# A change to a kernel

A Trainium2 kernel in raw Bass. Each change is traced through the code before it is run; then its result is given, and at the end why.

## The inputs

From the reference program:

~~~python
kernel_name = 'mk_adj_ffn_d1_adj_r2_3ab2ab'
~~~

The reference program's inputs, by name, type and shape:

~~~text
x: float32 [1354, 256]
adj: float32 [1354, 1354]
L0_gnn_weight: float32 [256, 256]
L0_gnn_bias: float32 [256]
L0_ffn_router_w: float32 [256, 8]
L0_ffn_router_b: float32 [8]
L0_ffn_w1: float32 [8, 256, 512]
L0_ffn_b1: float32 [8, 512]
L0_ffn_wg: float32 [8, 512, 512]
L0_ffn_bg: float32 [8, 512]
L0_ffn_wv: float32 [8, 512, 512]
L0_ffn_bv: float32 [8, 512]
L0_ffn_w2: float32 [8, 512, 256]
L0_ffn_b2: float32 [8, 256]
~~~

## The kernel

This version passes the check below. Parts that the changes do not touch are left out, as marked.

~~~python
from contextlib import ExitStack
import concourse.bass as bass
from concourse import mybir
F32 = mybir.dt.float32
F16 = mybir.dt.float16
I32 = mybir.dt.int32
U32 = mybir.dt.uint32
ALU = mybir.AluOpType
ACT = mybir.ActivationFunctionType
AX = mybir.AxisListType.X
EPS = 1e-5
P = 128
S_ADJ = 1024.0
S_W = 64.0
S_X = 2.0
def gnn_moe(nc, x, adj, gnn_w, gnn_b, router_w, router_b, w1, b1, wg, bg, wv, bv, w2, b2, out, rows_dram):
    N, D = x.shape
    E, _, H = w1.shape
    NT = -(-N // P)
    KD, KH = D // P, H // P
    ROW = D + E
    MAXT = (2 * N + E * P) // P
    LIN = MAXT + NT + 3
    C_W1, C_WG, C_WV, C_W2 = 0, KD * H, KD * H + KH * H, KD * H + 2 * KH * H
    C_END = C_W2 + KH * D
    HALF = C_WV
    PIECE = 1024
    assert C_END == 2 * HALF and HALF % PIECE == 0
    PIECES = C_END // PIECE
    CONV0 = 1
    SH = S_X * S_W
    SV = SH * S_W
    H_SB = 4.0 * S_X * S_W
    D_SC = S_ADJ ** -0.5
    OUT_STORES = 16 * NT
    X_PARTS = [(0, 4), (4, N // P)]
    LN_PARTS = [(0, 4), (4, NT)]
    def rows(t):
        return min(P, N - t * P)
    ctx = ExitStack()
    with ctx:
        def sb(name, shape, dt=F32):
            return ctx.enter_context(nc.sbuf_tensor(name, shape, dt))
        def sem(name):
            return ctx.enter_context(nc.semaphore(name))
        bank = [ctx.enter_context(nc.psum_tensor(f"bank{i}", [P, 512], F32)) for i in range(8)]
        ident = sb("ident", [P, P])
        before = sb("before", [P, P], F16)
        ones = sb("ones", [P, P], F16)
        iota_p = sb("iota_p", [P, P], F16)
        iota_s = sb("iota_s", [P, E * NT], F16)
        iota_e = sb("iota_e", [P, 2, E])
        token1 = sb("token1", [P, NT])
# ... lines 54 to 58 left out
        x_sb = sb("x_sb", [P, NT, D])
# ... lines 60 to 73 left out
        mv = sb("mv", [P, NT, 2])
        var1 = sb("var1", [P, NT])
        rstd1 = sb("rstd1", [P, NT])
        xn1 = sb("xn1", [P, 2, D])
        xnT1 = sb("xnT1", [P, 2, KD, NT * P], F16)
        h_sb = sb("h_sb", [P, NT, D])
        h_hi = sb("h_hi", [P, NT, D], F16)
# ... lines 81 to 86 left out
        mv2 = sb("mv2", [P, 2, 2])
        rstd2 = sb("rstd2", [P, 2])
        row = sb("row", [P, 4, ROW])
# ... lines 90 to 110 left out
        tiles_below = sb("tiles_below", [1, E, E])
        first = sb("first", [1, E])
        skip = sb("skip", [1, E - 1])
        passed = xn1[0:1].rearrange("p s d -> p (s d)")[:, 0:LIN * (E - 1)].rearrange("p (t e) -> p t e", e=E - 1)
        column = sb("column", [1, LIN])
        follows = sb("follows", [1, E // 2])
        parts = sb("parts", [1, E // 2])
# ... lines 118 to 122 left out
        dst = sb("dst", [P, E * NT], U32)
        dst_of = sb("dst_of", [P, LIN], U32)
# ... lines 125 to 128 left out
        gates = sb("gates", [P, LIN, E])
        y_out = sb("y_out", [P, D])
        arena = adj_split[:, 0].rearrange("p t n -> p (t n)")
        used = [0]
        def view(n, dt=F16):
            w = n * (2 if dt == F32 else 1)
            v = arena[:, used[0]:used[0] + w]
            used[0] += w
            return v.bitcast(F32) if dt == F32 else v
        xT_hi = view(KD * P).rearrange("p (k n) -> p k n", k=KD)
        xT_lo = view(KD * P).rearrange("p (k n) -> p k n", k=KD)
        hT_hi = view(KH * P).rearrange("p (k n) -> p k n", k=KH)
        hT_lo = view(KH * P).rearrange("p (k n) -> p k n", k=KH)
        silu = view(KH * P, F32).rearrange("p (k n) -> p k n", k=KH)
        gated = view(KH * P, F32).rearrange("p (k n) -> p k n", k=KH)
        y_sb = view(D, F32)
        landing = view(ROW, F32)
        xg = view(ROW, F32)
        gT_hi = view(KH * P).rearrange("p (k n) -> p k n", k=KH)
        gT_lo = view(KH * P).rearrange("p (k n) -> p k n", k=KH)
        x_in = [sem(f"x_in{n}") for n in range(3)]
# ... lines 150 to 154 left out
        row_out = [sem(f"row_out{s}") for s in range(4)]
        out_written = sem("out_written")
        summed = sem("summed")
        consts = sem("consts")
# ... lines 159 to 181 left out
        var_ready = sem("var_ready")
        rstd2_ready = sem("rstd2_ready")
        xn2_ready = sem("xn2_ready")
        xT2_psum = sem("xT2_psum")
        xT2_ready = sem("xT2_ready")
        score_psum = sem("score_psum")
        negm_ready = sem("negm_ready")
# ... lines 189 to 195 left out
        table_ready = sem("table_ready")
        src_ready = sem("src_ready")
        dst_ready = sem("dst_ready")
        w_zero = sem("w_zero")
# ... lines 200 to 202 left out
        first_copied = sem("first_copied")
        src_copied = sem("src_copied")
        dst_kept = sem("dst_kept")
        dst_copied = sem("dst_copied")
        gathered = sem("gathered")
        xg_ready = sem("xg_ready")
        xT_psum = sem("xT_psum")
        xhi_ready = sem("xhi_ready")
        x_ready = sem("x_ready")
        hid_psum = sem("hid_psum")
        hid_hi = sem("hid_hi")
# ... lines 214 to 221 left out
        y_ready = sem("y_ready")
        zero_ready = sem("zero_ready")
        block = ctx.enter_context(nc.Block())
        def expert_columns(buf, slot):
            v = buf[:, slot]
            return (v[:, C_W1:C_WG].rearrange("p (k n) -> p k n", k=KD), v[:, C_WG:C_WV].rearrange("p (k n) -> p k n", k=KH),
                    v[:, C_WV:C_W2].rearrange("p (k n) -> p k n", k=KH), v[:, C_W2:C_END].rearrange("p (k n) -> p k n", k=KH))
        def tiles_in_all(eng):
            return eng.value_load(table[0:1, E // 2:E // 2 + 1], min_val=E, max_val=MAXT)
        def expert_pair(eng, pair):
            word = eng.value_load(table[0:1, bass.ds(pair, 1)], min_val=0, max_val=(1 << 15) - 1)
            def field(value, least, most):
                return nc.s_assert_within(value, least, most, skip_runtime_bounds_check_because="the word was packed from such values")
            t0 = field(word & 63, 0, MAXT)
            n0 = field((word >> 6) & 15, 1, NT)
            n1 = field((word >> 10) & 15, 1, NT)
            t1 = nc.s_assert_within(t0 + n0, 1, MAXT, skip_runtime_bounds_check_because="all tiles together are MAXT at most")
            return [(0, 2 * pair, (2 * pair + (E - 1)) % E, t0, n0, t0 + 2),
                    (1, 2 * pair + 1, 2 * pair, t1, n1, (t1 + 2) * (word >> 14))]
# ... lines 241 to 251 left out
            def load_weights(e, g):
                if g == 0:
                    parts = ((w1, C_W1, C_WG), (wg, C_WG, C_WV))
                else:
                    parts = ((wv, C_WV, C_W2), (w2, C_W2, C_END))
                for src, a, b in parts:
                    v = src[bass.ds(e, 1)].rearrange("e (k p) n -> p (e k) n", p=P)
                    sp.dma_start(stage[:, a:b].rearrange("p (k n) -> p k n", k=v.shape[1]), v).then_inc(stage_in[g], 16)
# ... lines 260 to 278 left out
        def _(pool):
# ... lines 280 to 287 left out
            pool.iota(spare[:], [[1, 1]], base=N + 1, channel_multiplier=1, allow_small_or_imprecise_dtypes=True).then_inc(consts, 1)
            pool.memset(below[:], 1.0).then_inc(consts, 1)
            pool.memset(follows[:], float(1 << 14)).then_inc(consts, 1)
            pool.iota(tile_no[:], [[1, LIN]], base=0, channel_multiplier=0, allow_small_or_imprecise_dtypes=True).then_inc(consts, 1)
            pool.wait_ge(consts, 12)
            pool.affine_select(out=ident[:], in_=ident[:], compare_op=ALU.not_equal, fill=1.0, base=0,
                               pattern=[[-1, P]], channel_multiplier=1).then_inc(consts, 1)
            pool.affine_select(out=before[:], in_=ones[:], compare_op=ALU.is_gt, fill=0.0, base=0,
                               pattern=[[1, P]], channel_multiplier=-1).then_inc(consts, 1)
            pool.affine_select(out=below[:], in_=below[:], compare_op=ALU.is_gt, fill=0.0, base=0,
                               pattern=[[1, E], [-1, E]], channel_multiplier=0).then_inc(consts, 1)
            pool.memset(follows[:, E // 2 - 1:E // 2], 0.0).then_inc(consts, 1)
            for n, (a, b) in enumerate(LN_PARTS):
                pool.wait_ge(mv_ready, n + 1)
                pool.tensor_tensor(rstd1[:, a:b], var1[:, a:b], minus_half[:, a:b], ALU.pow).then_inc(rstd1_ready, 1)
                pool.wait_ge(rstd1_ready, n + 1)
                for t in range(a, b):
                    r = rows(t)
                    if t >= 2:
                        pool.wait_ge(xT1_psum, t - 1)
                    pool.tensor_scalar(xn1[0:r, t % 2, :], x_sb[0:r, t, :], mv[0:r, t, 0:1], rstd1[0:r, t:t + 1],
                                       ALU.subtract, ALU.mult).then_inc(xn1_ready, 1)
            for w in (w_hi, w_lo):
                pool.memset(w[:, 1, C_W2:C_END].bitcast(F32), 0.0).then_inc(w_zero, 1)
            pool.memset(gates[:, 0, :], 0.0).then_inc(w_zero, 1)
            pool.iota(dst_of[:, 0:1], [[1, 1]], base=N, channel_multiplier=1).then_inc(w_zero, 1)
            pool.wait_ge(zero_ready, 1)
            pool.dma_start(out[N:N + P, :], y_out[:]).then_inc(summed, 16)
# ... lines 316 to 318 left out
            def add_bias(t):
                r = rows(t)
                pool.tensor_tensor(x_sb[0:r, t, :], x_sb[0:r, t, :], gnn_b_sb[0:r, :], ALU.add).then_inc(xb_ready, 1)
# ... lines 322 to 338 left out
                                                 w_hi[:, 0, b:b + PIECE // 2], ALU.subtract)
                    if (a + PIECE) % HALF == 0:
                        ins.then_inc(w_ready, 1)
            def gather(to):
                pool.indirect_dma_start(out=to, out_offset=None, in_=rows_dram,
                                        in_offset=bass.IndirectOffsetOnAxis(ap=src_i[:, 0:1], axis=0)).then_inc(gathered, 16)
            def gather_column(c, copied, tile, count):
                pool.tensor_copy(src_i[:], src[:, bass.ds(c, 1)]).then_inc(copied, 1)
                pool.tensor_copy(dst_of[:, bass.ds(tile + 1, 1)], dst[:, bass.ds(c, 1)]).then_inc(dst_kept, 1)
                pool.wait_ge(table_ready, 1)
                pool.wait_ge(copied, count)
                gather(landing)
            def add_rows(tile1):
                pool.wait_ge(y_ready, tile1 + 1)
                pool.wait_ge(summed, 16 * tile1 + 16)
                pool.tensor_copy(dst_i[:], dst_of[:, bass.ds(tile1, 1)]).then_inc(dst_copied, 1)
                pool.wait_ge(table_ready, 1)
                pool.wait_ge(dst_copied, tile1 + 1)
                pool.indirect_dma_start(out=out, out_offset=bass.IndirectOffsetOnAxis(ap=dst_i[:, 0:1], axis=0),
                                        in_=y_out[:], in_offset=None, compute_op=ALU.add).then_inc(summed, 16)
            for s in range(4):
                pool.wait_ge(row_out[s], 16 * len(range(s, NT, 4)))
            pool.wait_ge(src_ready, 1)
            gather(xg)
            pool.wait_ge(dst_ready, 1)
            pool.tensor_copy(dst_of[:, 1:2], dst[:, 0:1]).then_inc(dst_kept, 1)
            pool.wait_ge(table_ready, 2)
            total = tiles_in_all(pool)
            c1 = pool.value_load(columns[0:1, 1:2], min_val=0, max_val=E * NT - 1)
            pool.wait_ge(gathered, 16)
            pool.tensor_copy(gates[:, 1, :], xg[:, D:ROW])
            gather_column(c1, first_copied, 1, 1)
            pool.wait_ge(w_zero, 4)
            pool.wait_ge(out_written, OUT_STORES)
            with pool.Fori(0, total) as i:
                left, kept = i + 1, i + 2
                pool.wait_ge(dst_kept, left)
                pool.wait_ge(gathered, 16 * i + 32)
                c = pool.value_load(columns[0:1, bass.ds(kept, 1)], min_val=0, max_val=E * NT - 1)
                pool.wait_ge(table_ready, 1)
                pool.wait_ge(xT_psum, left)
                pool.tensor_copy(xg[:, 0:D], landing[:, 0:D])
                pool.tensor_copy(gates[:, bass.ds(kept, 1), :], landing[:, D:ROW].unsqueeze(1)).then_inc(xg_ready, 1)
                pool.wait_ge(xg_ready, left)
                gather_column(c, src_copied, kept, left)
                add_rows(i)
            pool.wait_ge(dst_kept, total + 1)
            add_rows(total)
            pool.wait_ge(summed, 16 * total + 32)
            pool.wait_ge(gathered, 16 * total + 32)
        @block.scalar
        def _(act):
# ... lines 391 to 394 left out
            for n, b in enumerate((b1, bg, bv)):
                act.dma_start(bias_rows[n * E * KH:(n + 1) * E * KH, :], b.rearrange("e (k p) -> (e k) p", p=P)).then_inc(small_in, 16)
            act.wait_ge(gnn_w_in, 16)
            act.wait_ge(consts, 16)
            act.activation(gnn_w_hi[:], gnn_w_sb[:], ACT.Copy, scale=S_W).then_inc(gnn_w_scaled, 1)
            def adj_hi(j):
                r = rows(j)
                act.wait_ge(adj_in[j % 4], 16 * (j // 4 + 1))
                act.activation(adj_split[0:r, 0, j, :], adj_stage[j % 4][0:r, :], ACT.Copy, scale=S_ADJ).then_inc(adj_hi_ready, 1)
            def h_copy(t):
                r = rows(t)
                act.wait_ge(h_psum, t + 1)
                act.activation(h_sb[0:r, t, :], bank[t % 2][0:r, 0:D], ACT.Copy, scale=H_SB / SH).then_inc(h_ready, 1)
            def xT1_copy(t):
                r = rows(t)
                act.wait_ge(xT1_psum, t + 1)
                act.activation(xnT1[:, 0, :, t * P:t * P + r],
                               bank[2 + t % 2][:, 0:KD * P].rearrange("p (k n) -> p k n", k=KD)[:, :, 0:r],
                               ACT.Copy, scale=S_X).then_inc(xT1_hi, 1)
# ... lines 414 to 428 left out
            def weights_hi(slot, g, piece):
                a = g * HALF + piece * PIECE
                return act.activation(w_hi[:, slot, a:a + PIECE], stage[:, a:a + PIECE], ACT.Copy, scale=S_W)
            def xT2_copy(t):
                r, s = rows(t), t % 2
                act.wait_ge(xT2_psum, t + 1)
                act.activation(xnT2[:, s, :, 0:r], bank[2][:, 0:KD * P].rearrange("p (k n) -> p k n", k=KD)[:, :, 0:r],
                               ACT.Copy).then_inc(xT2_ready, 1)
            def exps(t):
                r, s = rows(t), t % 2
                act.wait_ge(negm_ready, t + 1)
                act.activation(ex[0:r, s, :], sc[0:r, s, :], ACT.Exp, bias=neg_m[0:r, s:s + 1],
                               accum_out=esum[0:r, s:s + 1]).then_inc(exp_ready, 1)
            for t in range(NT + 1):
                if t >= 1:
                    xT2_copy(t - 1)
                if CONV0 <= t < CONV0 + PIECES:
                    g, piece = divmod(t - CONV0, PIECES // 2)
                    a = (t - CONV0) * PIECE
                    if piece == 0:
                        act.wait_ge(stage_in[g], 32)
                    weights_hi(0, g, piece)
                    act.activation(stage[:, a:a + PIECE], stage[:, a:a + PIECE], ACT.Copy, scale=S_W).then_inc(w_hi_ready, 1)
                if t >= 1:
                    exps(t - 1)
            def x_hi(i):
                act.wait_ge(xT_psum, i + 1)
                act.activation(xT_hi, bank[7][:, 0:KD * P].rearrange("p (k n) -> p k n", k=KD), ACT.Copy,
                               scale=S_X).then_inc(xhi_ready, 1)
            def weights_hi_group(e, slot, g):
                act.wait_ge(stage_in[g], 32 * e + 64)
                for piece in range(HALF // PIECE):
                    weights_hi(slot, g, piece).then_inc(w_hi_ready, 1)
            def scaled_y(i, e):
                act.wait_ge(table_ready, 1)
                act.wait_ge(y_sb_ready, i + 1)
                act.wait_ge(summed, 16 * i + 16)
                act.activation(y_out[:], y_sb, ACT.Copy, scale=gates[:, bass.ds(i, 1), bass.ds(e, 1)]).then_inc(y_ready, 1)
            def hidden(i, slot):
                for half in range(2):
                    act.wait_ge(hid_psum, 2 * i + (half + 1))
                    for m in (2 * half, 2 * half + 1):
                        ins = act.activation(hT_hi[:, m, :], bank[half][:, (m % 2) * P:(m % 2 + 1) * P], ACT.Identity,
                                             bias=bias_of[:, slot, 0, m:m + 1])
                    ins.then_inc(hid_hi, 1)
                x_hi(i + 1)
            def gated_units(i, slot):
                for f in range(KH + 1):
                    if f < KH:
                        act.wait_ge(gv_psum, KH * i + (f + 1))
                        act.activation(silu[:, f, :], bank[2 + f][:, 0:P], ACT.Silu, scale=1.0 / SV,
                                       bias=bias_of[:, slot, 1, f:f + 1]).then_inc(silu_ready, 1)
                    if f >= 1:
                        act.wait_ge(gated_f32, KH * i + f)
                        act.activation(gT_hi[:, f - 1, :], gated[:, f - 1, :], ACT.Copy,
                                       scale=1.0 / SV).then_inc(gated_hi, 1)
            act.activation(warm[:], eps[:, 0:1], ACT.Silu)
            act.wait_ge(table_ready, 1)
            x_hi(0)
            with act.Fori(0, E // 2) as pair:
                for slot, e, e_before, t0, n, split_by in expert_pair(act, pair):
                    hidden(t0, slot)
# ... lines 491 to 508 left out
        def _(dve):
            links = [0]
            def mark(ins):
                links[0] += 1
                ins.then_inc(chain, 1)
                return links[0]
            def after(marked):
                dve.wait_ge(chain, marked)
# ... lines 517 to 538 left out
            def xT1_lo(t):
                r = rows(t)
                dve.wait_ge(xT1_hi, t + 1)
                dve.scalar_tensor_tensor(out=xnT1[:, 1, :, t * P:t * P + r],
                                         in0=bank[2 + t % 2][:, 0:KD * P].rearrange("p (k n) -> p k n", k=KD)[:, :, 0:r],
                                         scalar=S_X, in1=xnT1[:, 0, :, t * P:t * P + r],
                                         op0=ALU.mult, op1=ALU.subtract).then_inc(xT1_ready, 1)
# ... lines 546 to 570 left out
            def weights_lo(slot, g, piece):
                a = g * HALF + piece * PIECE
                return dve.scalar_tensor_tensor(out=w_lo[:, slot, a:a + PIECE], in0=stage[:, a:a + PIECE], scalar=S_W,
                                                in1=w_hi[:, slot, a:a + PIECE], op0=ALU.mult, op1=ALU.subtract)
            def residual(t):
                r, s = rows(t), t % 2
                dve.wait_ge(agg_psum, t + 1)
                dve.wait_ge(xb_ready, t + 1)
                dve.scalar_tensor_tensor(out=x_sb[0:r, t, :], in0=bank[s][0:r, 0:D], scalar=dinv_out[0:r, t:t + 1],
                                         in1=x_sb[0:r, t, :], op0=ALU.mult, op1=ALU.add).then_inc(x1_ready, 1)
            def normalise(t):
                r, s = rows(t), t % 2
                dve.wait_ge(rstd2_ready, t + 1)
                if t >= 4:
                    dve.wait_ge(row_out[t % 4], 16 * (t // 4))
                dve.tensor_scalar(row[0:r, t % 4, 0:D], x_sb[0:r, t, :], mv2[0:r, s, 0:1], rstd2[0:r, s:s + 1],
                                  ALU.subtract, ALU.mult).then_inc(xn2_ready, 1)
            def token_tiles(n, c, p):
                rc, sc_, rp, sp_ = rows(max(c, 0)), c % 2, rows(max(p, 0)), p % 2
# ... lines 590 to 649 left out
                    ins.then_inc(at_ready, 1)
                if c >= 0:
                    after(c6)
                    dve.scalar_tensor_tensor(out=row[0:rc, c % 4, D:ROW], in0=ex[0:rc, sc_, :], scalar=erec[0:rc, sc_:sc_ + 1],
                                             in1=mask[0:rc, c, :], op0=ALU.mult, op1=ALU.mult).then_inc(gate_ready, 1)
            dve.wait_ge(small_in, SMALL)
            dve.wait_ge(consts, 16)
            for t in range(NT):
                token_tiles(t, t - 1, t - 2)
            token_tiles(None, NT - 1, NT - 2)
# ... lines 660 to 693 left out
            a1 = mark(dve.tensor_tensor(column[:], column[:], tile_no[:], ALU.add))
            after(a1)
            dve.tensor_scalar(columns[:], column[:], float(E * NT - 1), None, ALU.min).then_inc(table_ready, 1)
            def x_lo(i):
                dve.wait_ge(xhi_ready, i + 1)
                dve.scalar_tensor_tensor(out=xT_lo, in0=bank[7][:, 0:KD * P].rearrange("p (k n) -> p k n", k=KD), scalar=S_X,
                                         in1=xT_hi, op0=ALU.mult, op1=ALU.subtract).then_inc(x_ready, 1)
            def weights_lo_group(e, slot, g):
                n = HALF // PIECE
                if g == 0:
                    after_e = nc.s_assert_within(e + 1, 1, E - 1, skip_runtime_bounds_check_because="it runs where an expert follows")
                    dve.tensor_copy(bias_of[:, slot], biases[:, :, bass.ds(after_e, 1), :].rearrange("p b e k -> p b (e k)"))
                for piece in range(n):
                    dve.wait_ge(w_hi_ready, 2 * n * e + (2 * n + g * n + piece + 1))
                    ins = weights_lo(slot, g, piece)
                ins.then_inc(w_ready, 1)
            def finish_y(i, e):
                dve.wait_ge(y_psum, i + 1)
                dve.scalar_tensor_tensor(out=y_sb, in0=bank[6][:, 0:D], scalar=1.0 / S_W,
                                         in1=b2_sb[:, bass.ds(e, 1), :].rearrange("p e d -> p (e d)"),
                                         op0=ALU.mult, op1=ALU.add).then_inc(y_sb_ready, 1)
            def hidden(i, slot, e_before):
                for half in range(2):
                    dve.wait_ge(hid_hi, 2 * i + (half + 1))
                    for m in (2 * half, 2 * half + 1):
                        ins = dve.scalar_tensor_tensor(out=hT_lo[:, m, :], in0=bank[half][:, (m % 2) * P:(m % 2 + 1) * P],
                                                       scalar=bias_of[:, slot, 0, m:m + 1], in1=hT_hi[:, m, :],
                                                       op0=ALU.add, op1=ALU.subtract)
                    ins.then_inc(hid_ready, 1)
                x_lo(i + 1)
                finish_y(i, e_before)
            def gated_units(i, slot):
                for f in range(KH + 1):
                    if f < KH:
                        dve.wait_ge(silu_ready, KH * i + (f + 1))
                        dve.scalar_tensor_tensor(out=gated[:, f, :], in0=bank[2 + f][:, P:2 * P], scalar=bias_of[:, slot, 2, f:f + 1],
                                                 in1=silu[:, f, :], op0=ALU.add, op1=ALU.mult).then_inc(gated_f32, 1)
                    if f >= 1:
                        dve.wait_ge(gated_hi, KH * i + f)
                        dve.scalar_tensor_tensor(out=gT_lo[:, f - 1, :], in0=gated[:, f - 1, :], scalar=1.0 / SV,
                                                 in1=gT_hi[:, f - 1, :], op0=ALU.mult, op1=ALU.subtract).then_inc(gated_ready, 1)
            x_lo(0)
            dve.wait_ge(b2_in, 16)
            with dve.Fori(0, E // 2) as pair:
                for slot, e, e_before, t0, n, split_by in expert_pair(dve, pair):
# ... lines 739 to 755 left out
        def _(pe):
            def three(o, a_hi, a_lo, b_hi, b_lo, start, stop):
                pe.matmul(o, a_hi, b_hi, start=start, stop=False, skip_group_check=True)
                pe.matmul(o, a_hi, b_lo, start=False, stop=False, skip_group_check=True)
                return pe.matmul(o, a_lo, b_hi, start=False, stop=stop, skip_group_check=True)
            pe.wait_ge(consts, 16)
            def xT1(t):
                r = rows(t)
                pe.wait_ge(xn1_ready, t + 1)
                if t >= 2:
                    pe.wait_ge(xT1_ready, t - 1)
                for k in range(KD):
                    ins = pe.transpose(bank[2 + t % 2][:, k * P:k * P + r], xn1[0:r, t % 2, k * P:(k + 1) * P], ident[0:r, 0:r])
                ins.then_inc(xT1_psum, 1)
            def h_rows(t):
                r = rows(t)
                pe.wait_ge(xT1_ready, t + 1)
                if t == 0:
                    pe.wait_ge(dve_consts, 1)
                if t >= 2:
                    pe.wait_ge(h_ready, t - 1)
                for k in range(KD):
                    ins = three(bank[t % 2][0:r, 0:D], xnT1[:, 0, k, t * P:t * P + r], xnT1[:, 1, k, t * P:t * P + r],
                                gnn_w_hi[:, k, :], gnn_w_lo[:, k, :], k == 0, k == KD - 1)
                ins.then_inc(h_psum, 1)
            def degrees(j):
                rj = rows(j)
                pe.wait_ge(adj_ready, j + 1)
                for t in range(NT):
                    r = rows(t)
                    for part in range(2):
                        ins = pe.matmul(bank[6][0:r, t:t + 1], adj_split[0:rj, part, j, t * P:t * P + r], ones[0:rj, 0:1],
                                        start=(j == 0 and t == 0 and part == 0), stop=(j == NT - 1 and part == 1), skip_group_check=True)
                return ins
# ... lines 790 to 815 left out
            def xT2(t):
                r, s = rows(t), t % 2
                pe.wait_ge(xn2_ready, t + 1)
                if t >= 1:
                    pe.wait_ge(xT2_ready, t)
                for k in range(KD):
                    ins = pe.transpose(bank[2][:, k * P:k * P + r], row[0:r, t % 4, k * P:(k + 1) * P], ident[0:r, 0:r])
                ins.then_inc(xT2_psum, 1)
            def score(t):
                r, s = rows(t), t % 2
                pe.wait_ge(xT2_ready, t + 1)
                if t >= 1:
                    pe.wait_ge(negm_ready, t)
                for k in range(KD):
                    ins = pe.matmul(bank[3][0:r, 0:E], xnT2[:, s, k, 0:r], router_w_sb[:, k, :], start=(k == 0), stop=(k == KD - 1))
                ins.then_inc(score_psum, 1)
            def ranks(t):
                r = rows(t)
                pe.wait_ge(mask_ready, t + 1)
                if t >= 1:
                    pe.wait_ge(at_ready, t)
                pe.matmul(bank[4][0:r, 0:E], before[0:r, 0:r], mask[0:r, t, :], start=True, stop=False)
                pe.matmul(bank[4][0:r, 0:E], ones[:, 0:r], seen[:, t, :], start=False, stop=True).then_inc(rank_psum, 1)
            def listing(t):
                r, s = rows(t), t % 2
                pe.wait_ge(at_ready, t + 1)
                for k in range(2):
                    ins = pe.matmul(bank[5][:, 0:E * NT], at_p[0:r, s, k, :], at_c[0:r, s, k, :],
                                    start=(t == 0 and k == 0), stop=(t == NT - 1 and k == 1), skip_group_check=True)
                ins.then_inc(list_psum, 1)
            def routing(t):
                score(t - 1)
                if t >= 2:
                    ranks(t - 2)
                if t >= 3:
                    listing(t - 3)
# ... lines 852 to 856 left out
            listing(NT - 2)
            listing(NT - 1)
            pe.matmul(bank[4][:, 0:E], ones[:, :], seen[:, NT, :], start=True, stop=True).then_inc(count_psum, 1)
            def xT(i, rows_there):
                pe.wait_ge(*rows_there)
                for k in range(KD):
                    ins = pe.transpose(bank[7][:, k * P:(k + 1) * P], xg[:, k * P:(k + 1) * P], ident[:, :])
                ins.then_inc(xT_psum, 1)
            pe.wait_ge(bias_ready, 1)
            pe.wait_ge(w_zero, 4)
            xT(0, (gathered, 16))
            pe.wait_ge(table_ready, 1)
            def output_layer(i, slot):
                w2_h, w2_l = expert_columns(w_hi, slot)[3], expert_columns(w_lo, slot)[3]
                for f in range(KH):
                    pe.wait_ge(gated_ready, KH * i + (f + 1))
                    ins = three(bank[6][:, 0:D], gT_hi[:, f, :], gT_lo[:, f, :], w2_h[:, f, :], w2_l[:, f, :],
                                f == 0, f == KH - 1)
                ins.then_inc(y_psum, 1)
            def expert_tile(i, e, slot, slot_before):
                w1_h, wg_h, wv_h, _ = expert_columns(w_hi, slot)
                w1_l, wg_l, wv_l, _ = expert_columns(w_lo, slot)
                pe.wait_ge(w_ready, 2 * e + 2)
                pe.wait_ge(x_ready, i + 1)
                for half in range(2):
                    for m in (2 * half, 2 * half + 1):
                        for k in range(KD):
                            c = slice(m * P, (m + 1) * P)
                            ins = three(bank[half][:, (m % 2) * P:(m % 2 + 1) * P], w1_h[:, k, c], w1_l[:, k, c],
                                        xT_hi[:, k, :], xT_lo[:, k, :], m % 2 == 0 and k == 0, k == KD - 1)
                    ins.then_inc(hid_psum, 1)
                xT(i + 1, (xg_ready, i + 1))
                output_layer(i, slot_before)
                def gate_value(f, k):
                    c = slice(f * P, (f + 1) * P)
                    three(bank[2 + f][:, 0:P], wg_h[:, k, c], wg_l[:, k, c], hT_hi[:, k, :], hT_lo[:, k, :], k == 0, k == KH - 1)
                    return three(bank[2 + f][:, P:2 * P], wv_h[:, k, c], wv_l[:, k, c], hT_hi[:, k, :], hT_lo[:, k, :],
                                 False, k == KH - 1)
# ... lines 895 to 911 left out
SMALL = 16 * 6
_INS = ["x", "adj", "L0_gnn_weight", "L0_gnn_bias", "L0_ffn_router_w", "L0_ffn_router_b", "L0_ffn_w1", "L0_ffn_b1",
        "L0_ffn_wg", "L0_ffn_bg", "L0_ffn_wv", "L0_ffn_bv", "L0_ffn_w2", "L0_ffn_b2"]
def kernel(**inputs):
# ... lines 916 to 921 left out
    for name in _INS:
        a = _np.ascontiguousarray(inputs[name])
        arrays[f"in_{name}"] = a
        args.append(nc.dram_tensor(f"in_{name}", a.shape, _mybir.dt.from_np(a.dtype), kind="ExternalInput").ap())
    n, d = inputs["x"].shape
    e = inputs["L0_ffn_b1"].shape[0]
    args.append(nc.dram_tensor("out", (n + P, d), _mybir.dt.float32, kind="ExternalOutput").ap())
    args.append(nc.dram_tensor("rows", (n, d + e), _mybir.dt.float32, kind="Internal").ap())
# ... lines 930 to 933 left out
~~~

## The check

Each version is built for the chip and then run in the instruction-level simulator with its race detector on. The run must end, and the outputs must be finite and agree with the reference within bounds. A version can fail by a data race, a semaphore race, a deadlock, NaN or inf, wrong values, a read of memory that it has not written, or a refusal by the build. The simulator fills memory that was never written with NaN and refuses most reads of bytes that still belong to an earlier tile. The race detector takes semaphore waits and drains, with what follows from them, as order. Queue order serves between TensorE's matmuls and transposes, except in the row-tile case below; on another engine it does not order a compute instruction's write after an earlier compute instruction's read, whatever the distance. It also counts as data races, when nothing orders them, two engines on one PSUM bank and 32-partition quadrant, reads included; two matmuls from different row tiles of one tiling mode into one bank and quadrant; and two Pool instructions in which different Q7 cores both read or both write the same 16 partitions, the cores being counted from each operand's start partition. A wait on an engine's compute instruction covers its earlier compute instructions. Most reads of SBUF or PSUM bytes last written under another tensor's name are refused, padding included.

## Change 1, to the kernel above

~~~diff
--- before.py
+++ after.py
@@ -12,7 +12,7 @@
 P = 128
 S_ADJ = 1024.0
 S_W = 64.0
-S_X = 2.0
+S_X = 1.0
 def gnn_moe(nc, x, adj, gnn_w, gnn_b, router_w, router_b, w1, b1, wg, bg, wv, bv, w2, b2, out, rows_dram):
     N, D = x.shape
     E, _, H = w1.shape
@@ -47,6 +47,7 @@
         ident = sb("ident", [P, P])
         before = sb("before", [P, P], F16)
         ones = sb("ones", [P, P], F16)
+        ident_half = sb("ident_half", [P, P], F16)
         iota_p = sb("iota_p", [P, P], F16)
         iota_s = sb("iota_s", [P, E * NT], F16)
         iota_e = sb("iota_e", [P, 2, E])
@@ -74,7 +75,7 @@
         mv = sb("mv", [P, NT, 2])
         var1 = sb("var1", [P, NT])
         rstd1 = sb("rstd1", [P, NT])
-        xn1 = sb("xn1", [P, 2, D])
+        xn = sb("xn", [P, 2, D])
         xnT1 = sb("xnT1", [P, 2, KD, NT * P], F16)
         h_sb = sb("h_sb", [P, NT, D])
         h_hi = sb("h_hi", [P, NT, D], F16)
@@ -111,7 +112,7 @@
         tiles_below = sb("tiles_below", [1, E, E])
         first = sb("first", [1, E])
         skip = sb("skip", [1, E - 1])
-        passed = xn1[0:1].rearrange("p s d -> p (s d)")[:, 0:LIN * (E - 1)].rearrange("p (t e) -> p t e", e=E - 1)
+        passed = xn[0:1].rearrange("p s d -> p (s d)")[:, 0:LIN * (E - 1)].rearrange("p (t e) -> p t e", e=E - 1)
         column = sb("column", [1, LIN])
         follows = sb("follows", [1, E // 2])
         parts = sb("parts", [1, E // 2])
@@ -143,7 +144,7 @@
         gated = view(KH * P, F32).rearrange("p (k n) -> p k n", k=KH)
         y_sb = view(D, F32)
         landing = view(ROW, F32)
-        xg = view(ROW, F32)
+        xT_bank = bank[7][:, 0:KD * P].bitcast(F16).rearrange("p (k n) -> p k n", n=P)
         gT_hi = view(KH * P).rearrange("p (k n) -> p k n", k=KH)
         gT_lo = view(KH * P).rearrange("p (k n) -> p k n", k=KH)
         x_in = [sem(f"x_in{n}") for n in range(3)]
@@ -182,6 +183,7 @@
         var_ready = sem("var_ready")
         rstd2_ready = sem("rstd2_ready")
         xn2_ready = sem("xn2_ready")
+        row_hi = sem("row_hi")
         xT2_psum = sem("xT2_psum")
         xT2_ready = sem("xT2_ready")
         score_psum = sem("score_psum")
@@ -205,7 +207,6 @@
         dst_kept = sem("dst_kept")
         dst_copied = sem("dst_copied")
         gathered = sem("gathered")
-        xg_ready = sem("xg_ready")
         xT_psum = sem("xT_psum")
         xhi_ready = sem("xhi_ready")
         x_ready = sem("x_ready")
@@ -222,6 +223,8 @@
         y_ready = sem("y_ready")
         zero_ready = sem("zero_ready")
         block = ctx.enter_context(nc.Block())
+        def halves(rows_f32):
+            return rows_f32[:, 0:D].bitcast(F16)
         def expert_columns(buf, slot):
             v = buf[:, slot]
             return (v[:, C_W1:C_WG].rearrange("p (k n) -> p k n", k=KD), v[:, C_WG:C_WV].rearrange("p (k n) -> p k n", k=KH),
@@ -294,6 +297,8 @@
                                pattern=[[-1, P]], channel_multiplier=1).then_inc(consts, 1)
             pool.affine_select(out=before[:], in_=ones[:], compare_op=ALU.is_gt, fill=0.0, base=0,
                                pattern=[[1, P]], channel_multiplier=-1).then_inc(consts, 1)
+            pool.affine_select(out=ident_half[:], in_=ones[:], compare_op=ALU.is_equal, fill=0.0, base=0,
+                               pattern=[[-1, P]], channel_multiplier=1).then_inc(consts, 1)
             pool.affine_select(out=below[:], in_=below[:], compare_op=ALU.is_gt, fill=0.0, base=0,
                                pattern=[[1, E], [-1, E]], channel_multiplier=0).then_inc(consts, 1)
             pool.memset(follows[:, E // 2 - 1:E // 2], 0.0).then_inc(consts, 1)
@@ -305,7 +310,7 @@
                     r = rows(t)
                     if t >= 2:
                         pool.wait_ge(xT1_psum, t - 1)
-                    pool.tensor_scalar(xn1[0:r, t % 2, :], x_sb[0:r, t, :], mv[0:r, t, 0:1], rstd1[0:r, t:t + 1],
+                    pool.tensor_scalar(xn[0:r, t % 2, :], x_sb[0:r, t, :], mv[0:r, t, 0:1], rstd1[0:r, t:t + 1],
                                        ALU.subtract, ALU.mult).then_inc(xn1_ready, 1)
             for w in (w_hi, w_lo):
                 pool.memset(w[:, 1, C_W2:C_END].bitcast(F32), 0.0).then_inc(w_zero, 1)
@@ -339,15 +344,17 @@
                                                  w_hi[:, 0, b:b + PIECE // 2], ALU.subtract)
                     if (a + PIECE) % HALF == 0:
                         ins.then_inc(w_ready, 1)
-            def gather(to):
-                pool.indirect_dma_start(out=to, out_offset=None, in_=rows_dram,
+            def gather():
+                pool.indirect_dma_start(out=landing, out_offset=None, in_=rows_dram,
                                         in_offset=bass.IndirectOffsetOnAxis(ap=src_i[:, 0:1], axis=0)).then_inc(gathered, 16)
-            def gather_column(c, copied, tile, count):
+            def next_tile(c, kept, copied, count, left):
+                pool.tensor_copy(gates[:, bass.ds(kept, 1), :], landing[:, D:ROW].unsqueeze(1))
+                pool.tensor_copy(dst_of[:, bass.ds(kept + 1, 1)], dst[:, bass.ds(c, 1)]).then_inc(dst_kept, 1)
                 pool.tensor_copy(src_i[:], src[:, bass.ds(c, 1)]).then_inc(copied, 1)
-                pool.tensor_copy(dst_of[:, bass.ds(tile + 1, 1)], dst[:, bass.ds(c, 1)]).then_inc(dst_kept, 1)
                 pool.wait_ge(table_ready, 1)
                 pool.wait_ge(copied, count)
-                gather(landing)
+                pool.wait_ge(xT_psum, left)
+                gather()
             def add_rows(tile1):
                 pool.wait_ge(y_ready, tile1 + 1)
                 pool.wait_ge(summed, 16 * tile1 + 16)
@@ -359,28 +366,22 @@
             for s in range(4):
                 pool.wait_ge(row_out[s], 16 * len(range(s, NT, 4)))
             pool.wait_ge(src_ready, 1)
-            gather(xg)
+            gather()
             pool.wait_ge(dst_ready, 1)
             pool.tensor_copy(dst_of[:, 1:2], dst[:, 0:1]).then_inc(dst_kept, 1)
             pool.wait_ge(table_ready, 2)
             total = tiles_in_all(pool)
             c1 = pool.value_load(columns[0:1, 1:2], min_val=0, max_val=E * NT - 1)
+            pool.wait_ge(w_zero, 4)
             pool.wait_ge(gathered, 16)
-            pool.tensor_copy(gates[:, 1, :], xg[:, D:ROW])
-            gather_column(c1, first_copied, 1, 1)
-            pool.wait_ge(w_zero, 4)
+            next_tile(c1, 1, first_copied, 1, 1)
             pool.wait_ge(out_written, OUT_STORES)
             with pool.Fori(0, total) as i:
-                left, kept = i + 1, i + 2
-                pool.wait_ge(dst_kept, left)
+                done, kept = i + 1, i + 2
+                pool.wait_ge(dst_kept, done)
                 pool.wait_ge(gathered, 16 * i + 32)
                 c = pool.value_load(columns[0:1, bass.ds(kept, 1)], min_val=0, max_val=E * NT - 1)
-                pool.wait_ge(table_ready, 1)
-                pool.wait_ge(xT_psum, left)
-                pool.tensor_copy(xg[:, 0:D], landing[:, 0:D])
-                pool.tensor_copy(gates[:, bass.ds(kept, 1), :], landing[:, D:ROW].unsqueeze(1)).then_inc(xg_ready, 1)
-                pool.wait_ge(xg_ready, left)
-                gather_column(c, src_copied, kept, left)
+                next_tile(c, kept, src_copied, done, kept)
                 add_rows(i)
             pool.wait_ge(dst_kept, total + 1)
             add_rows(total)
@@ -395,7 +396,7 @@
             for n, b in enumerate((b1, bg, bv)):
                 act.dma_start(bias_rows[n * E * KH:(n + 1) * E * KH, :], b.rearrange("e (k p) -> (e k) p", p=P)).then_inc(small_in, 16)
             act.wait_ge(gnn_w_in, 16)
-            act.wait_ge(consts, 16)
+            act.wait_ge(consts, 17)
             act.activation(gnn_w_hi[:], gnn_w_sb[:], ACT.Copy, scale=S_W).then_inc(gnn_w_scaled, 1)
             def adj_hi(j):
                 r = rows(j)
@@ -439,8 +440,15 @@
                 act.wait_ge(negm_ready, t + 1)
                 act.activation(ex[0:r, s, :], sc[0:r, s, :], ACT.Exp, bias=neg_m[0:r, s:s + 1],
                                accum_out=esum[0:r, s:s + 1]).then_inc(exp_ready, 1)
+            def row_halves(t):
+                r = rows(t)
+                act.wait_ge(xn2_ready, t + 1)
+                if t >= 4:
+                    act.wait_ge(row_out[t % 4], 16 * (t // 4))
+                act.activation(halves(row[0:r, t % 4, :])[:, 0:D], xn[0:r, t % 2, :], ACT.Copy, scale=S_X).then_inc(row_hi, 1)
             for t in range(NT + 1):
                 if t >= 1:
+                    row_halves(t - 1)
                     xT2_copy(t - 1)
                 if CONV0 <= t < CONV0 + PIECES:
                     g, piece = divmod(t - CONV0, PIECES // 2)
@@ -453,8 +461,7 @@
                     exps(t - 1)
             def x_hi(i):
                 act.wait_ge(xT_psum, i + 1)
-                act.activation(xT_hi, bank[7][:, 0:KD * P].rearrange("p (k n) -> p k n", k=KD), ACT.Copy,
-                               scale=S_X).then_inc(xhi_ready, 1)
+                act.activation(xT_hi, xT_bank[:, 0:KD], ACT.Copy).then_inc(xhi_ready, 1)
             def weights_hi_group(e, slot, g):
                 act.wait_ge(stage_in[g], 32 * e + 64)
                 for piece in range(HALF // PIECE):
@@ -581,9 +588,9 @@
             def normalise(t):
                 r, s = rows(t), t % 2
                 dve.wait_ge(rstd2_ready, t + 1)
-                if t >= 4:
-                    dve.wait_ge(row_out[t % 4], 16 * (t // 4))
-                dve.tensor_scalar(row[0:r, t % 4, 0:D], x_sb[0:r, t, :], mv2[0:r, s, 0:1], rstd2[0:r, s:s + 1],
+                if t >= 2:
+                    dve.wait_ge(xT2_psum, t - 1)
+                dve.tensor_scalar(xn[0:r, s, :], x_sb[0:r, t, :], mv2[0:r, s, 0:1], rstd2[0:r, s:s + 1],
                                   ALU.subtract, ALU.mult).then_inc(xn2_ready, 1)
             def token_tiles(n, c, p):
                 rc, sc_, rp, sp_ = rows(max(c, 0)), c % 2, rows(max(p, 0)), p % 2
@@ -650,10 +657,13 @@
                     ins.then_inc(at_ready, 1)
                 if c >= 0:
                     after(c6)
+                    dve.wait_ge(row_hi, c + 1)
+                    dve.scalar_tensor_tensor(out=halves(row[0:rc, c % 4, :])[:, D:2 * D], in0=xn[0:rc, sc_, :], scalar=S_X,
+                                             in1=halves(row[0:rc, c % 4, :])[:, 0:D], op0=ALU.mult, op1=ALU.subtract)
                     dve.scalar_tensor_tensor(out=row[0:rc, c % 4, D:ROW], in0=ex[0:rc, sc_, :], scalar=erec[0:rc, sc_:sc_ + 1],
                                              in1=mask[0:rc, c, :], op0=ALU.mult, op1=ALU.mult).then_inc(gate_ready, 1)
             dve.wait_ge(small_in, SMALL)
-            dve.wait_ge(consts, 16)
+            dve.wait_ge(consts, 17)
             for t in range(NT):
                 token_tiles(t, t - 1, t - 2)
             token_tiles(None, NT - 1, NT - 2)
@@ -695,9 +705,8 @@
             after(a1)
             dve.tensor_scalar(columns[:], column[:], float(E * NT - 1), None, ALU.min).then_inc(table_ready, 1)
             def x_lo(i):
-                dve.wait_ge(xhi_ready, i + 1)
-                dve.scalar_tensor_tensor(out=xT_lo, in0=bank[7][:, 0:KD * P].rearrange("p (k n) -> p k n", k=KD), scalar=S_X,
-                                         in1=xT_hi, op0=ALU.mult, op1=ALU.subtract).then_inc(x_ready, 1)
+                dve.wait_ge(xT_psum, i + 1)
+                dve.tensor_copy(xT_lo, xT_bank[:, KD:2 * KD]).then_inc(x_ready, 1)
             def weights_lo_group(e, slot, g):
                 n = HALF // PIECE
                 if g == 0:
@@ -758,14 +767,14 @@
                 pe.matmul(o, a_hi, b_hi, start=start, stop=False, skip_group_check=True)
                 pe.matmul(o, a_hi, b_lo, start=False, stop=False, skip_group_check=True)
                 return pe.matmul(o, a_lo, b_hi, start=False, stop=stop, skip_group_check=True)
-            pe.wait_ge(consts, 16)
+            pe.wait_ge(consts, 17)
             def xT1(t):
                 r = rows(t)
                 pe.wait_ge(xn1_ready, t + 1)
                 if t >= 2:
                     pe.wait_ge(xT1_ready, t - 1)
                 for k in range(KD):
-                    ins = pe.transpose(bank[2 + t % 2][:, k * P:k * P + r], xn1[0:r, t % 2, k * P:(k + 1) * P], ident[0:r, 0:r])
+                    ins = pe.transpose(bank[2 + t % 2][:, k * P:k * P + r], xn[0:r, t % 2, k * P:(k + 1) * P], ident[0:r, 0:r])
                 ins.then_inc(xT1_psum, 1)
             def h_rows(t):
                 r = rows(t)
@@ -819,7 +828,7 @@
                 if t >= 1:
                     pe.wait_ge(xT2_ready, t)
                 for k in range(KD):
-                    ins = pe.transpose(bank[2][:, k * P:k * P + r], row[0:r, t % 4, k * P:(k + 1) * P], ident[0:r, 0:r])
+                    ins = pe.transpose(bank[2][:, k * P:k * P + r], xn[0:r, s, k * P:(k + 1) * P], ident[0:r, 0:r])
                 ins.then_inc(xT2_psum, 1)
             def score(t):
                 r, s = rows(t), t % 2
@@ -857,14 +866,16 @@
             listing(NT - 2)
             listing(NT - 1)
             pe.matmul(bank[4][:, 0:E], ones[:, :], seen[:, NT, :], start=True, stop=True).then_inc(count_psum, 1)
-            def xT(i, rows_there):
-                pe.wait_ge(*rows_there)
-                for k in range(KD):
-                    ins = pe.transpose(bank[7][:, k * P:(k + 1) * P], xg[:, k * P:(k + 1) * P], ident[:, :])
+            def xT(i):
+                pe.wait_ge(gathered, 16 * i + 16)
+                for part in range(2):
+                    for k in range(KD):
+                        a = part * D + k * P
+                        ins = pe.transpose(xT_bank[:, part * KD + k], halves(landing)[:, a:a + P], ident_half[:, :])
                 ins.then_inc(xT_psum, 1)
             pe.wait_ge(bias_ready, 1)
             pe.wait_ge(w_zero, 4)
-            xT(0, (gathered, 16))
+            xT(0)
             pe.wait_ge(table_ready, 1)
             def output_layer(i, slot):
                 w2_h, w2_l = expert_columns(w_hi, slot)[3], expert_columns(w_lo, slot)[3]
@@ -877,6 +888,7 @@
                 w1_h, wg_h, wv_h, _ = expert_columns(w_hi, slot)
                 w1_l, wg_l, wv_l, _ = expert_columns(w_lo, slot)
                 pe.wait_ge(w_ready, 2 * e + 2)
+                pe.wait_ge(xhi_ready, i + 1)
                 pe.wait_ge(x_ready, i + 1)
                 for half in range(2):
                     for m in (2 * half, 2 * half + 1):
@@ -885,7 +897,7 @@
                             ins = three(bank[half][:, (m % 2) * P:(m % 2 + 1) * P], w1_h[:, k, c], w1_l[:, k, c],
                                         xT_hi[:, k, :], xT_lo[:, k, :], m % 2 == 0 and k == 0, k == KD - 1)
                     ins.then_inc(hid_psum, 1)
-                xT(i + 1, (xg_ready, i + 1))
+                xT(i + 1)
                 output_layer(i, slot_before)
                 def gate_value(f, k):
                     c = slice(f * P, (f + 1) * P)
~~~

### Trace

1. The hunks, in order.
- `S_X` goes from 2.0 to 1.0, which changes `SH`, `SV` and `H_SB`.
- New F16 tensor `ident_half` [P, P].
- `xn1` is renamed `xn`; `passed` follows it.
- `xg` is removed; `xT_bank` is an F16 view of `bank[7][:, 0:KD * P]`, 2·KD blocks of 128.
- Semaphore `row_hi` is added and `xg_ready` removed.
- `halves` gives an F16 view of the first D fp32 columns.
- Pool: one more `affine_select` on `consts`; gathers go to `landing` only; `next_tile` replaces `gather_column`; the copy into `xg` goes.
- The waits on `consts` go from 16 to 17 on act, dve and pe.
- Act: `row_halves` writes the hi half of `row`; `x_hi` copies `xT_bank[:, 0:KD]`.
- Dve: `normalise` writes `xn[:, s]` and waits on `xT2_psum` in place of `row_out`; `token_tiles` writes the lo half of `row`.
- Dve: `x_lo` waits on `xT_psum` in place of `xhi_ready` and copies `xT_bank[:, KD:2 * KD]`.
- Pe: `xT2` reads `xn`; `xT` transposes `halves(landing)` into bank 7 after `gathered`; `expert_tile` gains a wait on `xhi_ready`.

2. The count of `consts`. Pool waits for 12, then the passing code issues `ident`, `before`, `below` and the `follows` memset: 16. With `ident_half` there are five, so 17, which all three printed waits use. `ident_half` reads `ones` behind the same `pool.wait_ge(consts, 12)` as `before`. The pattern `[[-1, P]]` with `channel_multiplier=1` gives p − j, and `is_equal` keeps the one where p = j, so an identity results. The counts agree.

3. Legality of the new operands. `pe.transpose` has F16 input, F16 identity and F16 output. The Trainium skill, page "PSUM — Partial Sum Buffer", states that a transpose writes its input dtype uncast, and that 2-byte elements land at their own addresses when runs have unit step, even length and a 4-byte aligned start. Each block is 128 F16 elements at byte 256·(part·KD + k), which meets this. The view covers KD·128 fp32 columns, the same bytes as before. Act and dve read PSUM as F16 and write SBUF, with one PSUM input each. The operands meet these rules. SBUF grows by 256 bytes per partition and the arena shrinks; the total cannot be formed.

4. Scale. `S_X` enters `xT1_copy`, `xT1_lo`, `row_halves`, the lo half, and `SH`, `SV`, `H_SB`. `H_SB / SH` stays 4. Hi is fp16(xn) and lo is xn − hi, each D F16 elements, together the D fp32 columns of a row. The printed scales stay consistent; `aggregate` is left out.

5. Reuse of `xn` in the second phase. Slot s is written by `normalise(t)` and read by pe `xT2(t)`, act `row_halves(t)` and the dve lo-half instruction for c = t. Is the write of `normalise(t)` ordered after the readers of tile t − 2? Against pe: `dve.wait_ge(xT2_psum, t - 1)` needs `xT2(t-2)` done; t = 2 needs value 1, from `xT2(0)`. Against act: `dve.wait_ge(row_hi, c + 1)` with c = t − 2 stands in the previous `token_tiles` call, so it precedes. Against dve's own read: the lo-half instruction carries no increment, and queue order does not order a later write on dve. A later wait on `chain` would cover it, but the call of `normalise` and those waits are in the part of `token_tiles` that is left out. This point stays open.

6. Writes to `row`. `row_halves(t)` waits `row_out[t % 4]` at 16·(t // 4): t = 4 needs 16, the store of tile 0. The dve writes to the same slot follow `row_hi` ≥ c + 1, so they inherit that order. The lo half precedes the instruction that increments `gate_ready`, so a wait on `gate_ready` covers it. The store itself is left out. On act, `row_halves(t-1)` needs only `xn2_ready` and an earlier store, so no cycle appears before `xT2_copy`.

7. Overwriting `landing`. First gather: `gathered` = 16. Pe `xT(0)` waits 16 and raises `xT_psum` to 1. `next_tile(c1, 1, first_copied, 1, 1)` copies the gates from `landing`, then `src_i`; `pool.wait_ge(copied, count)` waits on the last of the three copies and covers the gate read; `pool.wait_ge(xT_psum, left)` with 1 covers the transposes. Trip i = 0: `gathered` ≥ 32, `xT_psum` ≥ 2 from `xT(1)`, which itself needs `gathered` ≥ 32, already issued. Trip i = 5: `gathered` ≥ 112, `xT_psum` ≥ 7 from `xT(6)`, which needs 112. Last trip i = total − 1: `xT_psum` ≥ total + 1 from `xT(total)`, called in `expert_tile(total - 1)`. Every gather is held until both readers finish. `gathered` cannot pass 16i + 16 before `xT(i)` ends, so pe's wait is met by one set of increments.

8. A cycle through `add_rows`? `add_rows(i)` now follows `xT_psum` ≥ i + 2 and needs `y_ready` ≥ i + 1, from `output_layer(i)`, which pe issues after `xT(i + 1)`. `xT(i + 1)` needs the gather of trip i − 1, issued before `add_rows(i - 1)`. The dependencies run forward.

9. Pe's write of bank 7. `xT(i + 1)` sits in `expert_tile(i)` after `pe.wait_ge(xhi_ready, i + 1)` and `pe.wait_ge(x_ready, i + 1)`, so both readers of tile i are done. Write after read is closed by these two lines.

10. The two readers of bank 7. What keeps act and dve apart? In the passing code `x_lo` began with `dve.wait_ge(xhi_ready, i + 1)`, so it ran after `x_hi(i)`. Now `x_hi(i)` has `act.wait_ge(xT_psum, i + 1)` and `x_lo(i)` has `dve.wait_ge(xT_psum, i + 1)`: one increment releases both. For i = 0, act runs `act.wait_ge(table_ready, 1)` then `x_hi(0)`; dve issues the `columns` instruction (`table_ready`), then `x_lo(0)` directly. The act wait covers dve instructions before that increment, never the later `x_lo(0)`. Dve has no wait on anything act increments at or after `x_hi(0)` before `x_lo(0)`. For i + 1 = 1, dve waits `hid_hi` ≥ 2, which act raises before `x_hi(1)`, so `x_lo(1)` is again unordered with `x_hi(1)`; the same holds on every later trip. Act reads bytes 0 to 256·KD and dve bytes 256·KD to 512·KD, both in bank 7 on all 128 partitions. The Trainium skill, page "PSUM — Partial Sum Buffer", states that a ScalarE read and a VectorE read of one bank and quadrant collide even on disjoint columns, and the race detector counts this pair. This is a data race on bank 7.

11. Weighing. The bank 7 conflict between `x_hi(0)` and `x_lo(0)` follows from printed lines and holds on every schedule, since no wait joins the two. The open point of step 5 would come earlier if real and would be a data race as well. No refusal, deadlock or semaphore fault was found ahead of it. The forecast is a failure by data race, reported at the latest at the first pair of reads of `xT_bank`.

Verdict before the run: it fails with a data race (chance of passing: 4 in 100).

### Result

The version failed with a data race.

~~~text
PsumBankConflict: PSUM bank conflict (core 0): Activation READ(bank7) and the earlier DVE READ(bank7) both use PSUM bank 7, partitions 0-31, and nothing orders them: the earlier instruction is DVE instruction #352 and engine Activation is only synchronized with DVE instructions through #344.
Prior Instruction I-1668 : DVE TensorCopy wait:S[xT_psum]>=1 out=[dt.float16@adj_split_set+256:[[29788, 128], [1, 256]]] in=[dt.float16@bank7_set+256:[[1024, 128], [1, 256]]]  update:S[x_ready]++1
Current Instruction I-609 : ACT Activation wait:S[xT_psum]>=1 out=[dt.float16@adj_split_set:[[29788, 128], [1, 256]]] in=[dt.float16@bank7_set:[[1024, 128], [1, 256]], 0, 1, 0] func=ActivationFunctionType.Copy  update:S[xhi_ready]++1
~~~

## Trying a fix

Step 10 found this fault: the Activation read is `x_hi(0)`, the DVE TensorCopy is `x_lo(0)`, both released by `xT_psum` at 1; Activation is synchronized only through DVE #344, not #352. `x_lo` must again wait on `xhi_ready`, which orders every tile's pair.

~~~diff
--- before.py
+++ after.py
@@ -706,5 +706,5 @@
             dve.tensor_scalar(columns[:], column[:], float(E * NT - 1), None, ALU.min).then_inc(table_ready, 1)
             def x_lo(i):
-                dve.wait_ge(xT_psum, i + 1)
+                dve.wait_ge(xhi_ready, i + 1)
                 dve.tensor_copy(xT_lo, xT_bank[:, KD:2 * KD]).then_inc(x_ready, 1)
             def weights_lo_group(e, slot, g):
~~~

`xhi_ready` at i + 1 comes after `x_hi(i)` has read bank 7, and `x_hi(i)` itself waits for the transposes, so `x_lo(i)` is ordered after both. The act queue raises `hid_hi` before `x_hi(i + 1)` without needing `x_ready`, so no cycle appears. No count or space changes. What remains is a fault in the loop or in the values that the first stop hid; the printed gather and gate orders hold. Chance of passing: 90 in 100.

The patched version passed the check.

The run confirms that `dve.wait_ge(xhi_ready, i + 1)` cures the fault in the simulator; the patched version was not run on a chip. It gives up the overlap of the two bank 7 reads and keeps the rest of the change. The forecast's "without needing `x_ready`" is false: `hid_hi` for tile i follows `hid_psum`, which needs `x_ready` at i + 1. It does not need the increment of `x_lo(i + 1)`, so no cycle arises.

## Why change 1 failed

The rule goes by PSUM bank and 32-partition quadrant, reads included, so disjoint columns do not help. It comes from the check and from the Trainium skill, page "PSUM — Partial Sum Buffer". That page reports the error status and mostly wrong data where the two reads overlap in time, so on a chip both can be expected when they do (not run). Before the change, the data dependence of `x_lo` on `xT_hi` needed the `xhi_ready` wait, which also kept the engines apart.

The trace in hindsight. The forecast was right, and step 10 decided it. One clause of step 10 is too wide: it ties the act wait to the `columns` increment, but `table_ready` reaches 2 (`pool.wait_ge(table_ready, 2)`) while act waits for 1, so that wait need not cover the instructions up to `columns`; the conclusion stands. Step 3 is wrong that the arena shrinks: it is `adj_split[:, 0]`, whose size stays, and only the part that the views use gets smaller. Step 5 rested on left-out lines of `token_tiles`, step 6 on the left-out store, and step 4 on aggregation lines that are left out. The patched version keeps `normalise`, `row_halves` and the lo-half instruction unchanged, so the doubt of step 5 was no fault for the check, and the scale, the `landing` order and the F16 transpose were accepted in the simulator; on a chip these are not run.

To carry over. When a change removes the data dependence between two engines' accesses to one PSUM bank and quadrant, check whether the dropped wait was also what kept those accesses apart. Disjoint columns and read-only access do not make that pair safe.
